# A change to a kernel

A Trainium2 kernel in raw Bass. Each change is traced through the code before it is run; then its result is given, and at the end why.

## The inputs

From the reference program:

~~~python
kernel_name = 'mk_seq_postln_d2_jaxref_r8_b38f14'
~~~

The reference program's inputs, by name, type and shape:

~~~text
L0_attn_x: float32 [1, 2048, 128]
L0_attn_w_qkv: float32 [3072, 128]
L0_attn_w_out: float32 [128, 1024]
L0_ffn_W1: float32 [128, 512]
L0_ffn_b1: float32 [512]
L0_ffn_W2: float32 [512, 128]
L0_ffn_b2: float32 [128]
L1_attn_dn_g: float32 [128]
L1_attn_dn_b: float32 [128]
L1_attn_gates_w: float32 [128, 384]
L1_attn_gates_b: float32 [384]
L1_attn_lr_w: float32 [128, 1]
L1_attn_lr_b: float32 [1]
L1_attn_out_w: float32 [128, 128]
L1_attn_out_b: float32 [128]
L1_attn_mn_g: float32 [128]
L1_attn_mn_b: float32 [128]
L1_attn_w1: float32 [128, 128]
L1_attn_b1: float32 [128]
L1_attn_w2: float32 [128, 128]
L1_attn_b2: float32 [128]
L1_ffn_routing_token: float32 [128]
L1_ffn_gamma_l: float32 [128]
L1_ffn_w1_l: float32 [64, 128]
L1_ffn_b1_l: float32 [64]
L1_ffn_w2_l: float32 [128, 64]
L1_ffn_b2_l: float32 [128]
L1_ffn_gamma_h: float32 [128]
L1_ffn_w1_h: float32 [512, 128]
L1_ffn_b1_h: float32 [512]
L1_ffn_w2_h: float32 [128, 512]
L1_ffn_b2_h: float32 [128]
~~~

## The kernel

This version passes the check below. Parts that the changes do not touch are left out, as marked.

~~~python
from contextlib import ExitStack
import numpy as np
import concourse.bass as bass
from concourse import mybir
F32 = mybir.dt.float32
F32R = mybir.dt.float32r
BF16 = mybir.dt.bfloat16
I32 = mybir.dt.int32
ALU = mybir.AluOpType
ACT = mybir.ActivationFunctionType
AX_X = mybir.AxisListType.X
P = 128
WINDOW = 32
def static(v):
    return isinstance(v, int)
def wait(eng, sem, value):
    if static(value) and value <= 0:
        return
    eng.wait_ge(sem, value)
def rope_tables(tokens, dim):
    half = dim // 2
# ... lines 22 to 38 left out
def build(nc, x, w_q, w_k, w_v, w_o, late_weights, row_vectors, kv_bias, out, late):
    T, C = x.shape
    INNER = w_v.shape[1]
    D = 64
    H = INNER // D
    NB = T // P
    G = 2
    GH = H // G
    PAIRS = GH // 2
    KEYS = 2 * WINDOW
    DV = D + 2
    SCALE = float(D) ** -0.5
    BLOCKED = -1e9
# ... lines 52 to 63 stand in the diff
    KVW = 2 * C + 1
    RSQ_LAST = 5 * TG
    VECTOR_SHARE = 1
# ... lines 67 to 101 left out
    with ExitStack() as ctx:
        scope = [ctx]
        def sb(name, shape, dt=F32):
            return scope[0].enter_context(nc.sbuf_tensor(name, shape, dt))
        def bank(name):
            return ctx.enter_context(nc.psum_tensor(name, [P, 512], F32))
        def sem(name):
            return ctx.enter_context(nc.semaphore(name))
        ident = sb("ident", [P, P])
        minus_half = sb("minus_half", [P, NB])
        r1 = sb("r1", [P, NB, C])
# ... lines 113 to 119 left out
        before = sb("before", [P, P])
# ... lines 121 to 129 left out
        cos = sb("cos", [P, T])
        sin = sb("sin", [P, T])
        wq = sb("wq", [P, INNER])
        wk = sb("wk", [P, INNER])
        x_sb = sb("x_sb", [P, NB, C])
        masks = sb("masks", [P, 2, KEYS])
# ... lines 136 to 160 stand in the diff
        scope[0] = ctx
        XA = sb("XA", [P, NB, C])
        XB = sb("XB", [P, NB, C])
        xT = sb("xT", [P, T])
# ... lines 165 to 214 left out
        low = sb("low", [P, 1])
# ... lines 216 to 227 left out
        S_banks = ctx.enter_context(nc.psum_tensor("S", [P, 2, 512], F32))
        S = S_banks[:, :, 0:PAIRS * KEYS].rearrange("p e (m k) -> p e m k", m=PAIRS)
        QK = [bank("QK0"), bank("QK1")]
        PT = bank("PT")
        VY = bank("VY")
        O_banks = ctx.enter_context(nc.psum_tensor("O", [P, 2, 512], F32))
        O_ps = O_banks[:, :, 0:PAIRS * DV].rearrange("p b (n d) -> p b n d", n=PAIRS)
        B = [S_banks[:, 0], S_banks[:, 1], QK[0][:], QK[1][:], PT[:], VY[:], O_banks[:, 0], O_banks[:, 1]]
        ld_x = [sem(f"ld_x{q}") for q in range(TG)]
        ld_ident, ld_masks, ld_wv, ld_wo = (sem("ld_" + n) for n in ("ident", "masks", "wv", "wo"))
# ... lines 238 to 243 stand in the diff
        mean_squares_done = sem("mean_squares_done")
        rms_done = sem("rms_done")
        squares_done = sem("squares_done")
        x_normalised = sem("x_normalised")
        xT_ps = sem("xT_ps")
        xT_kept = sem("xT_kept")
        scores_done = sem("scores_done")
# ... lines 251 to 255 left out
        rope_products_done = sem("rope_products_done")
        rope_done = sem("rope_done")
        xv_staged = sem("xv_staged")
        qk_zeroed = sem("qk_zeroed")
        v_ones = sem("v_ones")
        xv_split = sem("xv_split")
        wv_split = sem("wv_split")
        v_ps = sem("v_ps")
        v_kept = sem("v_kept")
        v_moved = [sem(f"v_moved{s}") for s in range(2)]
        o_ps = sem("o_ps")
        o_kept = sem("o_kept")
        oT_ps = sem("oT_ps")
        oT_done = sem("oT_done")
        y_ps = sem("y_ps")
# ... lines 271 to 277 stand in the diff
        second_roots_done = sem("second_roots_done")
        x1_ready = sem("x1_ready")
# ... lines 280 to 370 left out
        def _(sp):
            grp = lambda q: slice(GB * q, GB * q + GB)
            def load_x(q):
                sp.dma_start(x_sb[:, GB * q:GB * q + GB, :],
# ... lines 375 to 420 stand in the diff
                    c = slice(w * (u // 2 - 4), late["end"][0] if u // 2 == 3 + LATE_PIECES else w * (u // 2 - 3))
                    sp.dma_start(late_tile[:, c], late_weights[:, c]).then_inc(ld_late, 16)
                if u == 24:
                    sp.dma_start(rows[:].rearrange("p a c -> p (a c)"), row_vectors.unsqueeze(0).broadcast_to([P, 6 * C])).then_inc(ld_late, 16)
                if u == 25:
                    sp.dma_start(kv_bias_rows[:], kv_bias.unsqueeze(0).broadcast_to([P, KVW])).then_inc(ld_late, 16)
                    sp.dma_start(square_mask[:], squares_dram).then_inc(ld_late, 16)
                if u == 26:
                    sp.dma_start(before[:], before_dram).then_inc(ld_late, 16)
                    sp.dma_start(digit_units[:].rearrange("p r k -> p (r k)"),
                                 digit_dram.unsqueeze(0).broadcast_to([P, ROUNDS * DIGITS])).then_inc(ld_late, 16)
            out_v = out.rearrange("(n p) c -> p n c", p=P)
            for q in range(TG):
                sp.wait_ge(out_ready, q + 1)
                sp.wait_ge(share_done, q + 1)
                sp.dma_start(out_v[:, GB * q:GB * q + GB], XA[:, GB * q:GB * q + GB]).then_inc(stored, 16)
            sp.wait_ge(stored, 16 * TG)
# ... lines 438 to 475 stand in the diff
                wait(pe, oT_done, u - 1)
                for m in range(PAIRS):
# ... lines 478 to 495 stand in the diff
                pe.wait_ge(probsT_done, min(u + 2, UNITS))
                for m in range(PAIRS):
                    last = nc.tensor.transpose(PT[:, m * P:(m + 1) * P],
                                               o_sb[:, half(u), m].rearrange("p e d -> p (e d)"), ident[:])
                last.then_inc(oT_ps, 1)
            def project_out(u):
                pe.wait_ge(oT_done, u + 1)
                pe.wait_ge(v_kept, min(u + 6, UNITS))
# ... lines 504 to 527 stand in the diff
            for u in range(2):
                project_v(u)
            tok = lambda n: slice(n * P, (n + 1) * P)
            grp = lambda q: slice(q * 512, (q + 1) * 512)
            def to_channels(stage, q, src, arrived, count):
                t = stage * TG + q
                pe.wait_ge(arrived, count)
                wait(pe, channels_kept, t - 1)
# ... lines 536 to 542 left out
            def hidden1(q, js):
                pe.wait_ge(channels_kept, q + 1)
                for j in js:
                    n = NF * q + j
                    if q == 0:
                        pe.wait_ge((rope_products_done, rope_products_done, oT_done, r1_done)[j], (2 * UNITS, 2 * UNITS, UNITS, UNITS)[j])
                    wait(pe, hidden_kept, n - 3)
# ... lines 550 to 731 left out
            def ffn_piece(p):
                side, q = PIECES[p // PIECES_EACH]
                part = p % PIECES_EACH
                half = part % 2
# ... lines 736 to 826 left out
        def _(dve):
            count = [0]
            def chained(ins):
                count[0] += 1
# ... lines 831 to 843 stand in the diff
                wait(dve, probsT_ps, u - 1)
# ... lines 845 to 851 stand in the diff
                dve.wait_ge(o_ps, u + 1)
                wait(dve, oT_ps, u - 1)
                totals = inv_total[:, u % G].unsqueeze(3)
                nc.vector.reciprocal(totals, O_ps[:, :, :, D:D + 1]).then_inc(inverse_totals_done, 1)
# ... lines 856 to 878 stand in the diff
            def tile_aggregate(n):
                dve.wait_ge(dve_step, stats_at[n])
                count[0] += 1
                nc.vector.bn_aggr(mean_var[:, n, :], bn_parts[:, n, :]).then_inc(dve_step, 1)
                aggregate_at[n] = count[0]
            def group_root(q):
                dve.wait_ge(dve_step, aggregate_at[GB * q + GB - 1])
                nc.vector.tensor_scalar(var_eps[:, GB * q:GB * q + GB], mean_var[:, GB * q:GB * q + GB, 1], EPS, None,
                                        ALU.add).then_inc(roots_wanted, 1)
                roots[0] += 1
            def norm_request(src, q, meanwhile=lambda: None):
# ... lines 890 to 899 left out
                nc.vector.tensor_scalar(var_eps[:, GB * q:GB * q + GB], mean_var[:, GB * q:GB * q + GB, 1], EPS, None,
                                        ALU.add).then_inc(roots_wanted, 1)
                roots[0] += 1
            def standardise(dst, src, q, done, tiles=GB):
                dve.wait_ge(roots_done, roots[0] - (roots[0] - 1 - q) % TG)
                for n in range(GB * q, GB * q + tiles):
                    last = nc.vector.tensor_scalar(dst[:, n, :], src[:, n, :], mean_var[:, n, 0:1], rstd[:, n:n + 1],
                                                   ALU.subtract, ALU.mult)
                last.then_inc(done, 1)
            def normalise_x(n):
# ... lines 910 to 916 stand in the diff
            dve.wait_ge(ld_x[0], 16)
            for n in range(GB):
                last = nc.vector.tensor_tensor_reduce(out=xn[:, n, :], in0=x_sb[:, n, :], in1=x_sb[:, n, :],
# ... lines 920 to 932 stand in the diff
                if u < UNITS:
# ... lines 934 to 958 stand in the diff
            group_root(TG - 1)
            standardise(XA, r1, TG - 1, x1_ready)
            for q in range(TG):
                dve.wait_ge(ffn_ps, q + 1)
                dve.wait_ge(x1_biased, q + 1)
                nc.vector.tensor_tensor(XC[:, grp(q)], bank4(6 + q % 2), XB[:, grp(q)], ALU.add).then_inc(ffn_added, 1)
# ... lines 965 to 969 left out
            def normalised_keys(q):
                dve.wait_ge(roots_done, roots[0] - TG + q + 1)
                nc.vector.tensor_tensor(kv[:, grp(q), 0:C], kv[:, grp(q), 0:C],
                                        rstd[:, grp(q)].unsqueeze(2).broadcast_to([P, GB, C]), ALU.mult).then_inc(keys_normalised, 1)
            roots[0] += TG
            for q in range(TG):
                for n in range(GB * q, GB * q + GB):
                    dve.wait_ge(kv_ps, n + 1)
                    nc.vector.tensor_tensor(kv[:, n, 0:KVW], B[2 + n % 4][:, 0:KVW], kv_bias_rows[:], ALU.add).then_inc(kv_done, 1)
# ... lines 979 to 985 left out
            def mask_quarters(l, i):
                n = half_of(i)
                nc.vector.tensor_tensor(quarters_T[:, l, n], gram[:, n], masked(l), ALU.mult).then_inc(quarters_masked, 1)
            def invert_pairs(i):
                n = half_of(i)
                dve.wait_ge(gram_done, (i + 1) * TG // 2)
                nc.vector.tensor_tensor(squares_inv[:, n], gram[:, n], masked(NLEV + 1), ALU.mult).then_inc(dve_step, 1)
                nc.vector.tensor_tensor(squares_invT[:, n], gram[:, n], masked(NLEV), ALU.mult).then_inc(dve_step, 1)
# ... lines 994 to 1157 left out
            nc.vector.tensor_scalar(need[:], B[6][:, 0:1], -1.0, float(HEAVY), ALU.mult, ALU.add).then_inc(small_done, 1)
# ... lines 1159 to 1161 left out
            nc.vector.tensor_tensor(tied[:], tie[:], factor[:], ALU.mult).then_inc(small_done, 1)
            nc.vector.tensor_tensor(strict[:], strict[:], factor[:], ALU.mult).then_inc(small_done, 1)
# ... lines 1164 to 1166 left out
            nc.vector.tensor_tensor(sel[:], sel[:], strict[:], ALU.add).then_inc(selection_done, 1)
            for q in range(TG):
                dve.wait_ge(weighted, q + 1)
                nc.vector.tensor_tensor(XE[:, grp(q)], XE[:, grp(q)], XC[:, grp(q)], ALU.add).then_inc(combined, 1)
                dve.wait_ge(combined, q + 1)
                norm_request(XE, q, lambda: standardise(XA, XE, q - 1, out_ready, VECTOR_SHARE) if q >= 1 else None)
                nc.vector.tensor_scalar(minus_mean[:, grp(q)], mean_var[:, grp(q), 0], -1.0, None, ALU.mult).then_inc(mean_out, 1)
# ... lines 1174 to 1178 left out
        def _(act):
            def exponentials(u, e):
                act.wait_ge(max_done, 2 * u + e + 1)
                for m in range(PAIRS):
                    last = nc.scalar.activation(probs[:, u % G, m, e, :], probs[:, u % G, m, e, :], ACT.Exp, scale=-1.0,
                                                bias=negative_max[:, u % G, e, m:m + 1])
                last.then_inc(exp_done, 1)
            def keep_probsT(u):
                act.wait_ge(probsT_ps, u + 1)
                wait(act, o_ps, u - 1)
# ... lines 1189 to 1229 stand in the diff
            for n in range(GB, 2 * GB):
                squares(n)
            act.wait_ge(v_ones, 1)
# ... lines 1233 to 1236 left out
            def from_transposes(stage, q, dst, scale=None, bias=None):
                t = stage * TG + q
                act.wait_ge(channels_ps, t + 1)
                if scale is None:
                    nc.scalar.copy(dst[:, grp(q)], B[t % 2]).then_inc(channels_kept, 1)
                else:
                    nc.scalar.activation(dst[:, grp(q)], B[t % 2], ACT.Identity, bias=bias, scale=scale).then_inc(channels_kept, 1)
# ... lines 1244 to 1247 left out
            for u in range(UNITS + 3):
# ... lines 1249 to 1261 left out
                    keep_probsT(u - 1)
                if u == UNITS + 1:
# ... lines 1264 to 1274 stand in the diff
                relus(q - 1, range(NF))
            relus(TG - 1, range(NF))
            act.wait_ge(ld_late, LATE_LOADS)
            nc.scalar.mul(W["w_l1"], W["w_l1"], W["gam_l"]).then_inc(gains_folded, 1)
            nc.scalar.mul(W["w_h1"], W["w_h1"], W["gam_h"]).then_inc(gains_folded, 1)
# ... lines 1280 to 1298 left out
            for s in range(TG + 1):
                if s < TG:
                    from_transposes(2, s, khT_flat)
                if s >= 1:
# ... lines 1303 to 1306 left out
                    nc.scalar.copy(gram_across[upper, n], products[upper, :, lower]).then_inc(gram_done, 1)
# ... lines 1308 to 1377 left out
            for q in range(TG):
# ... lines 1379 to 1384 left out
                for n in range(GB * q + VECTOR_SHARE, GB * q + GB):
                    last = nc.scalar.mul(XA[:, n, :], XA[:, n, :], rstd[:, n:n + 1])
                last.then_inc(share_done, 1)
# ... lines 1388 to 1410 stand in the diff
                pool.wait_ge(squares_done, 1 if k == 1 else GB * (k - 1) + 1)
                nc.gpsimd.tensor_scalar(mean2[:, n0:n1], stat[:, n0:n1], 1.0 / C, 1e-6, ALU.mult,
                                        ALU.add).then_inc(mean_squares_done, 1)
# ... lines 1414 to 1419 stand in the diff
                by_parity = lambda t: t[:, w].rearrange("p (e m d) -> p e m d", e=2, m=PAIRS)
                last = nc.gpsimd.tensor_tensor(by_parity(wv_low), wv[:, w].rearrange("p (m e d) -> p e m d", e=2, m=PAIRS),
                                               by_parity(wv_high).bitcast(F32), ALU.subtract)
            last.then_inc(wv_split, 1)
            grp = lambda q: slice(GB * q, GB * q + GB)
# ... lines 1425 to 1428 left out
                nc.gpsimd.tensor_tensor(rstd[:, grp(q)], var_eps[:, grp(q)], minus_half[:, grp(q)], ALU.pow).then_inc(roots_done, 1)
            for u in range(UNITS):
                for q in range(2):
# ... lines 1432 to 1438 stand in the diff
            def second_root(q, op, bound):
                pool.wait_ge(roots_done, roots[0])
                v = own_variance[:, grp(q)]
                pooled(nc.gpsimd.tensor_tensor(v, mean_var[:, grp(q), 1], rstd[:, grp(q)], ALU.mult))
                pooled(nc.gpsimd.tensor_tensor(v, v, rstd[:, grp(q)], ALU.mult))
# ... lines 1444 to 1453 left out
            for q in range(TG):
                pool.wait_ge(x1_ready, q + 1)
                nc.gpsimd.tensor_tensor(XB[:, grp(q)], XA[:, grp(q)], spread(row["b_f2"]), ALU.add).then_inc(x1_biased, 1)
# ... lines 1457 to 1466 left out
            for q in range(TG):
                nc.gpsimd.tensor_tensor(XE[:, grp(q)], XA[:, grp(q)], spread(row["b_m2"]), ALU.add).then_inc(mlp_bias_added, 1)
            pool.wait_ge(mlp_bias_added, TG)
            pool.wait_ge(delta_bias_kept, 1)
            for q in range(TG):
                nc.gpsimd.tensor_tensor(XC[:, grp(q)], XA[:, grp(q)], spread(delta_bias[:]), ALU.add).then_inc(delta_bias_added, 1)
# ... lines 1473 to 1492 left out
def lay_out(inputs):
# ... lines 1494 to 1517 left out
    late, at = {}, 0
# ... lines 1519 to 1543 left out
~~~

## The check

Each version is built for the chip and then run in the instruction-level simulator with its race detector on. The run must end, and the outputs must be finite and agree with the reference within bounds. A version can fail by a data race, a semaphore race, a deadlock, NaN or inf, wrong values, a read of memory that it has not written, or a refusal by the build. The simulator fills memory that was never written with NaN and refuses most reads of bytes that still belong to an earlier tile. The race detector takes semaphore waits and drains, with what follows from them, as order. Queue order serves between TensorE's matmuls and transposes, except in the row-tile case below; on another engine it does not order a compute instruction's write after an earlier compute instruction's read, whatever the distance. It also counts as data races, when nothing orders them, two engines on one PSUM bank and 32-partition quadrant, reads included; two matmuls from different row tiles of one tiling mode into one bank and quadrant; and two Pool instructions in which different Q7 cores both read or both write the same 16 partitions, the cores being counted from each operand's start partition. A wait on an engine's compute instruction covers its earlier compute instructions. Most reads of SBUF or PSUM bytes last written under another tensor's name are refused, padding included.

## Change 1, to the kernel above

~~~diff
--- before.py
+++ after.py
@@ -52,12 +52,16 @@
     NCH = INNER // P
     UNITS = NB * G
     UG = 4 * G
-    V_SLOTS = 3
+    BT = 2 * P
+    HG = 4
+    MP = H // HG // 2
+    V_SLOTS = 4
+    XV = 8
     LATE_PIECES = 8
     LATE_LOADS = 16 * (LATE_PIECES + 5)
     TG = T // 512
     GB = NB // TG
-    XT_STEP = {2 * n - 5: n for n in range(GB, NB)}
+    XT_STEP = {2 * n - 7: n for n in range(GB, NB)}
     NF = late["b_f1"][1] - late["b_f1"][0]
     NHF = late["b_h1"][1] - late["b_h1"][0]
     LF = late["w_l1"][1] - late["w_l1"][0]
@@ -136,25 +140,30 @@
         wv = sb("wv", [P, INNER])
         wo = sb("wo", [P, NCH, C])
         xn = sb("xn", [P, NB, C])
-        xnT = sb("xnT", [P, T])
+        xnT = sb("xnT", [P, GB, P])
+        wq_high = sb("wq_high", [P, INNER], F32R)
+        wq_low = sb("wq_low", [P, INNER], F32R)
+        wk_high = sb("wk_high", [P, INNER], F32R)
+        wk_low = sb("wk_low", [P, INNER], F32R)
         wv_high = sb("wv_high", [P, INNER], F32R)
         wv_low = sb("wv_low", [P, INNER], F32R)
-        xv_high = sb("xv_high", [P, NB, P + D], F32R)
-        xv_low = sb("xv_low", [P, NB, P + D], F32R)
+        xv_high = sb("xv_high", [P, XV, 2, P], F32R)
+        xv_low = sb("xv_low", [P, XV, 2, P], F32R)
+        warm_bf = sb("warm_bf", [P, P], BF16)
         stat = sb("stat", [P, NB])
         mean2 = sb("mean2", [P, NB])
         rms = sb("rms", [P, NB])
-        t_cos = sb("t_cos", [P, G, GH, P])
-        t_sin = sb("t_sin", [P, G, GH, P])
-        t_swap = sb("t_swap", [P, G, GH, P])
-        qk = sb("qk", [P, G, GH, WINDOW + P])
-        zeros = sb("zeros", [P, PAIRS, WINDOW])
+        t_cos = sb("t_cos", [P, G, 2 * MP, BT])
+        t_sin = sb("t_sin", [P, G, 2 * MP, BT])
+        t_swap = sb("t_swap", [P, G, 2 * MP, BT])
+        qk = sb("qk", [P, HG, 2 * MP, WINDOW + BT])
+        zeros = sb("zeros", [P, MP, WINDOW])
         negative_max = sb("negative_max", [P, G, 2, PAIRS])
         inv_total = sb("inv_total", [P, G, 2, PAIRS])
         probs = sb("probs", [P, G, PAIRS, 2, KEYS])
         probsT = sb("probsT", [P, G, PAIRS, P])
-        v_own = sb("v_own", [P, V_SLOTS, 2, H // 2, DV])
-        v_before = sb("v_before", [P, 2, 2, H // 2, DV])
+        v_own = sb("v_own", [P, V_SLOTS, 2, 2, PAIRS, DV])
+        v_before = sb("v_before", [P, 2, 2, 2, PAIRS, DV])
         o_sb = sb("o_sb", [P, G, PAIRS, 2, D])
         oT = sb("oT", [P, NCH, P])
         first.close()
@@ -238,6 +247,7 @@
         ld_qk = [sem(f"ld_qk{h}") for h in range(G)]
         ld_rope = [sem(f"ld_rope{q}") for q in range(3)]
         swapped = [sem(f"swapped{g}") for g in range(G)]
+        first_keys_swapped = sem("first_keys_swapped")
         stored = sem("stored")
         dve_step = sem("dve_step")
         pool_step = sem("pool_step")
@@ -271,7 +281,11 @@
         r1_done = sem("r1_done")
         inverse_totals_done = sem("inverse_totals_done")
         k_tail_kept = sem("k_tail_kept")
-        wq_scaled = sem("wq_scaled")
+        qk_weights_high = sem("qk_weights_high")
+        wq_low_done = sem("wq_low_done")
+        wk_low_done = sem("wk_low_done")
+        x_scaled = sem("x_scaled")
+        warm_set = sem("warm_set")
         ld_late = sem("ld_late")
         roots_wanted = sem("roots_wanted")
         roots_done = sem("roots_done")
@@ -375,46 +389,48 @@
                              x[512 * q:512 * q + 512, :].rearrange("(n p) c -> p n c", p=P)).then_inc(ld_x[q], 16)
             def swap_halves(u, sides=(0, 2)):
                 sp.wait_ge(rope_products_done, 2 * u + sides[1])
-                c = slice(PAIRS * sides[0], PAIRS * sides[1])
+                c = slice(MP * sides[0], MP * sides[1])
                 for r in range(0, P, D // 2):
                     other = r ^ (D // 2)
                     sp.dma_start(t_swap[other:other + D // 2, u % G, c], t_sin[r:r + D // 2, u % G, c]).then_inc(swapped[u % G], 16)
-            def move_v(b):
+            def move_v(w):
                 sp.wait_ge(qk_zeroed, 3)
-                sp.wait_ge(v_kept, G * b + G)
-                wait(sp, o_ps, G * b - G)
-                to, own, last = v_before[:, b % 2], v_own[:, b % V_SLOTS], v_own[:, (b - 1) % V_SLOTS]
-                sp.dma_start(to[32:64], own[0:32]).then_inc(v_moved[b % 2], 16)
-                sp.dma_start(to[96:128], own[64:96]).then_inc(v_moved[b % 2], 16)
-                sp.dma_start(to[64:96, 0], own[32:64, 0]).then_inc(v_moved[b % 2], 16)
-                sp.dma_start(to[0:32, 1], own[96:128, 1]).then_inc(v_moved[b % 2], 16)
-                if b > 0:
-                    sp.dma_start(to[64:96, 1], last[32:64, 1]).then_inc(v_moved[b % 2], 16)
-                    sp.dma_start(to[0:32, 0], last[96:128, 0]).then_inc(v_moved[b % 2], 16)
+                sp.wait_ge(v_kept, 2 * w + 2)
+                wait(sp, o_ps, 2 * w - 2)
+                to, own, last = v_before[:, w % 2], v_own[:, w % V_SLOTS], v_own[:, (w - 2) % V_SLOTS]
+                sp.dma_start(to[32:64], own[0:32]).then_inc(v_moved[w % 2], 16)
+                sp.dma_start(to[96:128], own[64:96]).then_inc(v_moved[w % 2], 16)
+                sp.dma_start(to[64:96, :, 0], own[32:64, :, 0]).then_inc(v_moved[w % 2], 16)
+                sp.dma_start(to[0:32, :, 1], own[96:128, :, 1]).then_inc(v_moved[w % 2], 16)
+                sp.dma_start(to[64:96, 1, 1], own[32:64, 0, 1]).then_inc(v_moved[w % 2], 16)
+                sp.dma_start(to[0:32, 1, 0], own[96:128, 0, 0]).then_inc(v_moved[w % 2], 16)
+                if w >= 2:
+                    sp.dma_start(to[64:96, 0, 1], last[32:64, 1, 1]).then_inc(v_moved[w % 2], 16)
+                    sp.dma_start(to[0:32, 0, 0], last[96:128, 1, 0]).then_inc(v_moved[w % 2], 16)
             def load_rope(h, cols):
                 sp.dma_start(cos[:, cols], cos_dram[:, cols]).then_inc(ld_rope[h], 16)
                 sp.dma_start(sin[:, cols], sin_dram[:, cols]).then_inc(ld_rope[h], 16)
             load_x(0)
             sp.dma_start(ident[:], ident_dram).then_inc(ld_ident, 16)
-            load_rope(0, slice(0, P))
+            load_rope(0, slice(0, BT))
             sp.dma_start(wv[:], w_v).then_inc(ld_wv, 16)
-            load_rope(1, slice(P, 4 * P))
+            load_rope(1, slice(BT, 2 * BT))
             sp.dma_start(masks[:], mask_dram).then_inc(ld_masks, 16)
             load_x(1)
             swap_halves(0, (0, 1))
-            swap_halves(0, (1, 2))
+            swap_halves(1)
             sp.dma_start(wo[:], w_o.rearrange("(n p) c -> p n c", p=P)).then_inc(ld_wo, 16)
-            swap_halves(1)
             swap_halves(2)
+            load_x(2)
             for u in range(UNITS):
-                if u % G == 0:
-                    move_v(u // G)
+                if u % 2 == 0:
+                    move_v(u // 2)
                 if u + 3 < UNITS:
                     swap_halves(u + 3)
                 for q in range(1, TG):
                     if u == UG * q - 7:
                         load_rope(2, slice(512 * q, 512 * q + 512))
-                    if q > 1 and u == UG * q - 16:
+                    if q > 2 and u == UG * q - 18:
                         load_x(q)
                 if u % 2 == 1 and u // 2 in range(4, 4 + LATE_PIECES):
                     w = late["end"][0] // LATE_PIECES
@@ -438,38 +454,48 @@
         @block.tensor
         def _(pe):
             half = lambda u: u % G
-            block_of = lambda u: slice(u // G * P, u // G * P + P)
             def project_qk(u, j):
-                w = (wq, wk)[j]
+                b, g = u // HG, u % HG
+                high, low = ((wq_high, wq_low), (wk_high, wk_low))[j]
+                xs = slice(2 * b % XV, 2 * b % XV + 2)
                 wait(pe, rope_products_done, 2 * (u - 1) + j + 1)
-                for m in range(PAIRS):
-                    f = slice((PAIRS * half(u) + m) * P, (PAIRS * half(u) + m + 1) * P)
-                    last = nc.tensor.matmul(QK[j][:, m * P:(m + 1) * P], w[:, f], xnT[:, block_of(u)], start=True, stop=True)
+                for m in range(MP):
+                    f = slice((MP * g + m) * P, (MP * g + m + 1) * P)
+                    to = QK[j][:, m * BT:(m + 1) * BT]
+                    if j == 0 and m == 0:
+                        pe.wait_ge(xv_staged, max(2 * b, b + 1))
+                    nc.tensor.matmul(to, high[:, f], xv_high[:, xs, 0], start=True, stop=False)
+                    nc.tensor.matmul(to, low[:, f], xv_high[:, xs, 0], start=False, stop=False)
+                    if j == 0 and m == 0:
+                        pe.wait_ge(xv_split, max(2 * b, b + 1))
+                    last = nc.tensor.matmul(to, high[:, f], xv_low[:, xs, 0], start=False, stop=True)
                 last.then_inc(qk_ps, 1)
-            def project_v(u):
-                b = u // G
-                pe.wait_ge(xv_split, 1 + max(b - GB + 1, 0))
-                wait(pe, r1_done, u - 5)
-                wait(pe, v_kept, u)
-                pe.wait_ge(xT_kept, 1 + sum(s <= u - 2 for s in XT_STEP))
+            def project_v(v):
+                b, h = 2 * (v // 4) + v % 2, v % 4 // 2
+                pe.wait_ge(xv_split, max(b - 1, b // 2 + 1))
+                wait(pe, r1_done, v - 5)
+                wait(pe, v_kept, v)
+                pe.wait_ge(xT_kept, 2 + sum(s <= v - 2 for s in XT_STEP))
                 for e in range(2):
-                    tok = slice(D * e, D * e + P)
-                    f = slice((half(u) * 2 + e) * GH * D // 2, (half(u) * 2 + e + 1) * GH * D // 2)
+                    high, low = (t[:, b % XV].rearrange("p d t -> p (d t)")[:, D * e:D * e + P] for t in (xv_high, xv_low))
+                    f = slice((h * 2 + e) * GH * D // 2, (h * 2 + e + 1) * GH * D // 2)
                     to = VY[:, e * GH * D // 2:(e + 1) * GH * D // 2]
-                    nc.tensor.matmul(to, xv_high[:, b, tok], wv_high[:, f], start=True, stop=False)
-                    nc.tensor.matmul(to, xv_high[:, b, tok], wv_low[:, f], start=False, stop=False)
-                    last = nc.tensor.matmul(to, xv_low[:, b, tok], wv_high[:, f], start=False, stop=True)
+                    nc.tensor.matmul(to, high, wv_high[:, f], start=True, stop=False)
+                    nc.tensor.matmul(to, high, wv_low[:, f], start=False, stop=False)
+                    last = nc.tensor.matmul(to, low, wv_high[:, f], start=False, stop=True)
                 last.then_inc(v_ps, 1)
             def scores(u):
                 pe.wait_ge(rope_done, 2 * u + 2)
                 wait(pe, max_done, 2 * u)
-                for m in range(PAIRS):
+                for s in range(PAIRS):
+                    b, m = s // MP, s % MP
                     for i in range(P // WINDOW):
+                        at = P * b + WINDOW * i
                         for e in range(2):
                             r = slice(D * e, D * e + D)
-                            last = nc.tensor.matmul(S[WINDOW * i:WINDOW * i + WINDOW, e ^ (i // 2), m, :],
-                                                    qk[r, half(u), m, WINDOW * (i + 1):WINDOW * (i + 2)],
-                                                    qk[r, half(u), PAIRS + m, WINDOW * i:WINDOW * i + KEYS], start=True, stop=True)
+                            last = nc.tensor.matmul(S[WINDOW * i:WINDOW * i + WINDOW, e ^ (i // 2), s, :],
+                                                    qk[r, u % HG, m, WINDOW + at:2 * WINDOW + at],
+                                                    qk[r, u % HG, MP + m, at:at + KEYS], start=True, stop=True)
                 last.then_inc(scores_done, 1)
             def transpose_probs(u):
                 pe.wait_ge(exp_done, 2 * u + 2)
@@ -478,18 +504,19 @@
                     last = nc.tensor.transpose(PT[:, m * P:(m + 1) * P], probs[:, half(u), m].rearrange("p e k -> p (e k)"), ident[:])
                 last.then_inc(probsT_ps, 1)
             def attend(u):
-                b = u // G
+                w = u // 2
                 pe.wait_ge(probsT_done, u + 1)
-                pe.wait_ge(v_moved[b % 2], 96 * (b // 2 + 1) - 32 * (1 - b % 2))
+                pe.wait_ge(v_moved[w % 2], 96 + 128 * (w // 2))
                 wait(pe, o_kept, u)
-                for m in range(PAIRS):
+                for s in range(PAIRS):
+                    b, m = s // MP, s % MP
                     for i in range(P // WINDOW):
                         for e in range(2):
                             r = slice(D * (e ^ (i // 2)), D * (e ^ (i // 2)) + D)
-                            v = v_own[r, b % V_SLOTS, e] if i % 2 else v_before[r, b % 2, e]
-                            last = nc.tensor.matmul(O_ps[WINDOW * i:WINDOW * i + WINDOW, e, m, 0:D + 1],
-                                                    probsT[r, half(u), m, WINDOW * i:WINDOW * i + WINDOW],
-                                                    v[:, PAIRS * half(u) + m, 0:D + 1], start=True, stop=True)
+                            v = v_own[r, w % V_SLOTS, b, e] if i % 2 else v_before[r, w % 2, b, e]
+                            last = nc.tensor.matmul(O_ps[WINDOW * i:WINDOW * i + WINDOW, e, s, 0:D + 1],
+                                                    probsT[r, half(u), s, WINDOW * i:WINDOW * i + WINDOW],
+                                                    v[:, MP * (u % 2) + m, 0:D + 1], start=True, stop=True)
                 last.then_inc(o_ps, 1)
             def transpose_out(u):
                 pe.wait_ge(o_kept, u + 1)
@@ -504,24 +531,29 @@
                 if u == 0:
                     pe.wait_ge(ld_wo, 16)
                 wait(pe, r1_done, u)
-                for m in range(PAIRS):
-                    n = PAIRS * half(u) + m
-                    last = nc.tensor.matmul(VY[:, 0:C], oT[:, n, :], wo[:, n, :], start=(m == 0), stop=(m == PAIRS - 1))
+                for s in range(PAIRS):
+                    b, m = s // MP, s % MP
+                    last = nc.tensor.matmul(VY[:, P * b:P * b + P], oT[:, PAIRS * half(u) + s, :], wo[:, MP * (u % HG) + m, :],
+                                            start=(m == 0), stop=(m == MP - 1))
                 last.then_inc(y_ps, 1)
             def transpose_x(n, u):
-                pe.wait_ge(x_normalised, n + 1)
+                pe.wait_ge(x_scaled, n - GB + 1)
                 pe.wait_ge(v_kept, u + 2)
                 wait(pe, r1_done, u - 3)
                 nc.tensor.transpose(VY[:, 0:P], xn[:, n, :], ident[:]).then_inc(xT_ps, 1)
+            pe.wait_ge(warm_set, 1)
+            for _ in range(56):
+                nc.tensor.matmul(QK[0][:, 0:P], warm_bf[:], warm_bf[:], start=True, stop=True)
             pe.wait_ge(ld_ident, 16)
             pe.wait_ge(x_normalised, GB)
-            for i in range(GB):
-                last = nc.tensor.transpose(PT[:, i * P:(i + 1) * P], xn[:, i, :], ident[:])
-            last.then_inc(xT_ps, 1)
-            pe.wait_ge(xT_kept, 1)
+            for half_group, bank_of in enumerate((PT, VY)):
+                for i in range(2):
+                    last = nc.tensor.transpose(bank_of[:, i * P:(i + 1) * P], xn[:, 2 * half_group + i, :], ident[:])
+                last.then_inc(xT_ps, 1)
             for u in range(3):
-                pe.wait_ge(wq_scaled, min(u, 1) + 1)
-                pe.wait_ge(ld_qk[min(u, 1)], 32)
+                pe.wait_ge(qk_weights_high, 2 * (u // 2) + 2)
+                pe.wait_ge(wq_low_done, u // 2 + 1)
+                pe.wait_ge(wk_low_done, u // 2 + 1)
                 for j in range(2):
                     project_qk(u, j)
             pe.wait_ge(wv_split, 2)
@@ -831,13 +863,13 @@
                 ins.then_inc(dve_step, 1)
                 dve.wait_ge(dve_step, count[0])
             def rope_products(u):
-                tok = slice(u // G * P, u // G * P + P)
+                tok = slice(u // HG * BT, u // HG * BT + BT)
                 for j in range(2):
                     dve.wait_ge(qk_ps, 2 * u + j + 1)
                     wait(dve, rope_done, 2 * (u - 1))
                     for dst, table in ((t_cos, cos), (t_sin, sin)):
-                        last = nc.vector.tensor_tensor(dst[:, u % G, PAIRS * j:PAIRS * j + PAIRS], QK[j][:].rearrange("p (m t) -> p m t", m=PAIRS),
-                                                       table[:, tok].unsqueeze(1).broadcast_to([P, PAIRS, P]), ALU.mult)
+                        last = nc.vector.tensor_tensor(dst[:, u % G, MP * j:MP * j + MP], QK[j][:].rearrange("p (m t) -> p m t", m=MP),
+                                                       table[:, tok].unsqueeze(1).broadcast_to([P, MP, BT]), ALU.mult)
                     last.then_inc(rope_products_done, 1)
             def mask_scores(u):
                 dve.wait_ge(scores_done, u + 1)
@@ -845,7 +877,7 @@
                 for e in range(2):
                     for m in range(PAIRS):
                         last = nc.vector.tensor_tensor_reduce(out=probs[:, u % G, m, e, :], in0=S[:, e, m, :],
-                                                              in1=masks[:, min(u // G, 1), :], scale=-1.0, scalar=3e38, op0=ALU.add,
+                                                              in1=masks[:, 0 if u < HG and m < MP else 1, :], scale=-1.0, scalar=3e38, op0=ALU.add,
                                                               op1=ALU.min, accum_out=negative_max[:, u % G, e, m:m + 1])
                     last.then_inc(max_done, 1)
             def normalise(u):
@@ -856,23 +888,34 @@
                 dve.wait_ge(inverse_totals_done, u + 1)
                 nc.vector.tensor_tensor(o_sb[:, u % G].rearrange("p m e d -> p e m d"), O_ps[:, :, :, 0:D],
                                         totals.broadcast_to([P, 2, PAIRS, D]), ALU.mult).then_inc(o_kept, 1)
-            def split_x(n0, n1):
-                dve.wait_ge(xv_staged, 1 + max(n1 - GB, 0))
-                own = xnT[:, P * n0:P * n1].rearrange("p (n t) -> p n t", n=n1 - n0)
-                n = slice(n0, n1)
-                nc.vector.tensor_tensor(xv_low[:, n, 0:P], own, xv_high[:, n, 0:P].bitcast(F32), ALU.subtract)
-                nc.vector.tensor_tensor(xv_low[:, n, P:P + D], own[:, :, 0:D], xv_high[:, n, P:P + D].bitcast(F32),
-                                        ALU.subtract).then_inc(xv_split, 1)
+            def split_x(n):
+                dve.wait_ge(xv_staged, n - 1)
+                nc.vector.tensor_tensor(xv_low[:, n % XV], xnT[:, n % GB].unsqueeze(1).broadcast_to([P, 2, P]),
+                                        xv_high[:, n % XV].bitcast(F32), ALU.subtract).then_inc(xv_split, 1)
+            def split_first_x(h):
+                dve.wait_ge(xv_staged, h + 1)
+                n = slice(2 * h, 2 * h + 2)
+                for d in range(2):
+                    last = nc.vector.tensor_tensor(xv_low[:, n, d], (PT, VY)[h][:, 0:BT].rearrange("p (n t) -> p n t", n=2),
+                                                   xv_high[:, n, d].bitcast(F32), ALU.subtract)
+                last.then_inc(xv_split, 1)
+            def split_wq(h):
+                w = slice(h * GH * D, (h + 1) * GH * D)
+                dve.wait_ge(ld_qk[h], 32)
+                dve.wait_ge(qk_weights_high, 2 * h + 1)
+                nc.vector.scalar_tensor_tensor(wq_low[:, w], wq[:, w], SCALE, wq_high[:, w].bitcast(F32), ALU.mult,
+                                               ALU.subtract).then_inc(wq_low_done, 1)
             def residual(u):
-                b = u // G
+                b = slice(2 * (u // HG), 2 * (u // HG) + 2)
                 dve.wait_ge(y_ps, u + 1)
                 wait(dve, r1_done, u)
-                onto = x_sb if u % G == 0 else r1
-                nc.vector.tensor_tensor(r1[:, b, :], onto[:, b, :], VY[:, 0:C], ALU.add).then_inc(r1_done, 1)
+                onto = x_sb if u % HG == 0 else r1
+                nc.vector.tensor_tensor(r1[:, b, :], onto[:, b, :], VY[:, 0:BT].rearrange("p (n c) -> p n c", n=2),
+                                        ALU.add).then_inc(r1_done, 1)
             roots = [0]
             stats_at, aggregate_at = {}, {}
             def tile_statistics(n):
-                dve.wait_ge(r1_done, G * n + G)
+                dve.wait_ge(r1_done, HG * (n // 2) + HG)
                 count[0] += 1
                 nc.vector.bn_stats(bn_parts[:, n, :], r1[:, n, :]).then_inc(dve_step, 1)
                 stats_at[n] = count[0]
@@ -910,7 +953,7 @@
                 dve.wait_ge(rms_done, n // GB + 1)
                 dve.wait_ge(ld_x[n // GB], 16)
                 nc.vector.tensor_scalar(xn[:, n, :], x_sb[:, n, :], rms[:, n:n + 1], None, ALU.mult).then_inc(x_normalised, 1)
-            nc.vector.memset(v_own[:].rearrange("p s e n d -> p (s e n) d")[:, :, D:DV], 1.0).then_inc(v_ones, 1)
+            nc.vector.memset(v_own[:].rearrange("p s b e n d -> p (s b e n) d")[:, :, D:DV], 1.0).then_inc(v_ones, 1)
             grp = lambda q: slice(GB * q, GB * q + GB)
             bank4 = lambda b: B[b].rearrange("p (n c) -> p n c", n=GB)
             spread = lambda v: v.unsqueeze(1).broadcast_to([P, GB, C])
@@ -920,13 +963,15 @@
                                                       scale=1.0, scalar=0.0, op0=ALU.mult, op1=ALU.add,
                                                       accum_out=stat[:, n:n + 1])
             last.then_inc(squares_done, 1)
+            split_wq(0)
             for n in range(GB):
                 normalise_x(n)
+            split_first_x(0)
             dve.wait_ge(ld_rope[0], 32)
-            for u in range(2):
-                rope_products(u)
-            split_x(0, GB)
-            dve.wait_ge(ld_rope[1], 32)
+            rope_products(0)
+            split_wq(1)
+            rope_products(1)
+            split_first_x(1)
             rope_products(2)
             dve.wait_ge(ld_masks, 16)
             for u in range(UNITS + 4):
@@ -934,25 +979,26 @@
                     mask_scores(u)
                 if u >= 4:
                     residual(u - 4)
+                if u + 3 == HG:
+                    dve.wait_ge(ld_rope[1], 32)
                 if u + 3 < UNITS and (u + 3) % UG == 0:
                     dve.wait_ge(ld_rope[2], 32 * ((u + 3) // UG))
                 if u + 3 < UNITS:
                     rope_products(u + 3)
                 if 2 <= u < UNITS + 2:
                     normalise(u - 2)
-                if u + 1 in XT_STEP:
-                    normalise_x(XT_STEP[u + 1])
-                if u - 2 in XT_STEP:
-                    split_x(XT_STEP[u - 2], XT_STEP[u - 2] + 1)
-                if u % G == 0 and 3 <= u // G < NB + 2:
-                    tile_statistics(u // G - 3)
-                if u % G == 0 and 4 <= u // G < NB + 2:
-                    tile_aggregate(u // G - 4)
+                if u - 1 in XT_STEP:
+                    split_x(XT_STEP[u - 1])
+                if u >= 8 and u % 4 < 2:
+                    tile_statistics(2 * (u // 4 - 2) + u % 4)
+                if u >= 9 and 1 <= u % 4 < 3:
+                    tile_aggregate(2 * (u // 4 - 2) + u % 4 - 1)
                 for q in range(TG - 1):
                     if u == UG * q + 15:
                         group_root(q)
                     if u == (UNITS - 3, UNITS - 2, UNITS + 1)[q]:
                         standardise(XA, r1, q, x1_ready)
+            tile_statistics(NB - 2)
             tile_statistics(NB - 1)
             for n in range(NB - 2, NB):
                 tile_aggregate(n)
@@ -1189,41 +1235,54 @@
                 nc.scalar.copy(probsT[:, u % G], PT[:].rearrange("p (m q) -> p m q", m=PAIRS)).then_inc(probsT_done, 1)
             def keep_v(u):
                 act.wait_ge(v_ps, u + 1)
-                b, h = u // G, u % G
-                if b >= V_SLOTS:
-                    act.wait_ge(o_ps, G * (b - V_SLOTS + 1))
-                    act.wait_ge(v_moved[b % 2], 96 * ((b - 2) // 2 + 1) - 32 * (1 - b % 2))
-                nc.scalar.copy(v_own[:, b % V_SLOTS, :, PAIRS * h:PAIRS * h + PAIRS, 0:D],
+                w = u // 2
+                if w >= V_SLOTS:
+                    act.wait_ge(o_ps, 2 * (w - V_SLOTS) + 2)
+                    act.wait_ge(v_moved[w % 2], 96 + 128 * ((w - 2) // 2))
+                nc.scalar.copy(v_own[:, w % V_SLOTS, u % 2, :, :, 0:D],
                                VY[:].rearrange("p (e m d) -> p e m d", e=2, m=PAIRS)).then_inc(v_kept, 1)
             def keep_oT(u):
                 act.wait_ge(oT_ps, u + 1)
                 wait(act, y_ps, u - 1)
                 nc.scalar.copy(oT[:, PAIRS * (u % G):PAIRS * (u % G) + PAIRS, :],
                                PT[:].rearrange("p (n q) -> p n q", n=PAIRS)).then_inc(oT_done, 1)
-            def stage_x(n0, n1):
-                act.wait_ge(xT_kept, 1 + max(n1 - GB, 0))
-                own = xnT[:, P * n0:P * n1].rearrange("p (n t) -> p n t", n=n1 - n0)
-                nc.scalar.copy(xv_high[:, n0:n1, 0:P], own)
-                nc.scalar.copy(xv_high[:, n0:n1, P:P + D], own[:, :, 0:D]).then_inc(xv_staged, 1)
+            def normalise_x(n):
+                act.wait_ge(rms_done, n // GB + 1)
+                nc.scalar.mul(xn[:, n, :], x_sb[:, n, :], rms[:, n:n + 1]).then_inc(x_scaled, 1)
+            def stage_x(n):
+                act.wait_ge(xT_kept, n - 1)
+                nc.scalar.copy(xv_high[:, n % XV], xnT[:, n % GB].unsqueeze(1).broadcast_to([P, 2, P])).then_inc(xv_staged, 1)
+            def stage_first_x(h):
+                act.wait_ge(xT_ps, h + 1)
+                for d in range(2):
+                    last = nc.scalar.copy(xv_high[:, 2 * h:2 * h + 2, d], (PT, VY)[h][:, 0:BT].rearrange("p (n t) -> p n t", n=2))
+                last.then_inc(xv_staged, 1)
             def keep_xnT(n):
-                act.wait_ge(xT_ps, n - GB + 2)
-                nc.scalar.copy(xnT[:, P * n:P * n + P], VY[:, 0:P]).then_inc(xT_kept, 1)
+                act.wait_ge(xT_ps, n - 1)
+                wait(act, xv_split, n - GB - 1)
+                nc.scalar.copy(xnT[:, n % GB], VY[:, 0:P]).then_inc(xT_kept, 1)
             half = lambda t, h: t[:, h * GH * D:(h + 1) * GH * D]
+            def split_qk_weights(h):
+                act.wait_ge(ld_qk[h], 32)
+                nc.scalar.mul(half(wq_high, h), half(wq, h), SCALE).then_inc(qk_weights_high, 1)
+                nc.scalar.copy(half(wk_high, h), half(wk, h)).then_inc(qk_weights_high, 1)
             for h in range(G):
                 act.dma_start(half(wq, h), half(w_q, h)).then_inc(ld_qk[h], 16)
                 act.dma_start(half(wk, h), half(w_k, h)).then_inc(ld_qk[h], 16)
-            for h in range(G):
-                act.wait_ge(ld_qk[h], 32)
-                nc.scalar.mul(half(wq, h), half(wq, h), SCALE).then_inc(wq_scaled, 1)
-            act.wait_ge(xT_ps, 1)
-            nc.scalar.copy(xnT[:, 0:GB * P], PT[:]).then_inc(xT_kept, 1)
-            stage_x(0, GB)
+            split_qk_weights(0)
+            stage_first_x(0)
+            split_qk_weights(1)
+            stage_first_x(1)
             act.wait_ge(ld_wv, 16)
             for h in range(G):
                 w = slice(h * GH * D, (h + 1) * GH * D)
                 last = nc.scalar.copy(wv_high[:, w].rearrange("p (e m d) -> p e m d", e=2, m=PAIRS),
                                       wv[:, w].rearrange("p (m e d) -> p e m d", e=2, m=PAIRS))
             last.then_inc(wv_split, 1)
+            act.wait_ge(rope_products_done, 2)
+            for r in range(0, P, D // 2):
+                other = r ^ (D // 2)
+                act.dma_start(t_swap[other:other + D // 2, 0, MP:], t_sin[r:r + D // 2, 0, MP:]).then_inc(first_keys_swapped, 16)
             def squares(n):
                 act.wait_ge(ld_x[n // GB], 16)
                 nc.scalar.activation(xn[:, n, :], x_sb[:, n, :], ACT.Square, accum_out=stat[:, n:n + 1]).then_inc(squares_done, 1)
@@ -1264,11 +1323,13 @@
                     act.wait_ge(ld_late, LATE_LOADS)
                     relus(0, range(2))
                     from_transposes(0, 1, xT)
-                if u - 1 in XT_STEP:
-                    stage_x(XT_STEP[u - 1], XT_STEP[u - 1] + 1)
+                if u in XT_STEP:
+                    stage_x(XT_STEP[u])
+                if u + 1 in XT_STEP:
+                    normalise_x(XT_STEP[u + 1])
                 for q in range(2, TG):
-                    if UG * q - 13 <= u < UG * q - 9:
-                        squares(GB * q + u - UG * q + 13)
+                    if UG * q - 15 <= u < UG * q - 11:
+                        squares(GB * q + u - UG * q + 15)
             relus(0, range(2, NF))
             for q in range(2, TG):
                 from_transposes(0, q, xT)
@@ -1388,23 +1449,27 @@
         @block.gpsimd
         def _(pool):
             def rope_sum(u):
-                h = u % G
-                if u >= G:
-                    pool.wait_ge(scores_done, u - G + 1)
-                    pool.wait_ge(rope_done, 2 * (u - G) + 2)
-                    nc.gpsimd.tensor_tensor(qk[:, h, PAIRS:, 0:WINDOW], qk[:, h, PAIRS:, P:P + WINDOW], zeros[:],
+                h, g = u % G, u % HG
+                if u >= HG:
+                    pool.wait_ge(scores_done, u - HG + 1)
+                    pool.wait_ge(rope_done, 2 * (u - HG) + 2)
+                    nc.gpsimd.tensor_tensor(qk[:, g, MP:, 0:WINDOW], qk[:, g, MP:, BT:BT + WINDOW], zeros[:],
                                             ALU.add).then_inc(k_tail_kept, 1)
-                pool.wait_ge(rope_products_done, 2 * u + 2)
-                pool.wait_ge(swapped[h], 64 * (u // G + 1) + (64 if h == 0 else 0))
-                wait(pool, k_tail_kept, u - G + 1)
+                wait(pool, k_tail_kept, u - HG + 1)
                 for j in range(2):
-                    c = slice(PAIRS * j, PAIRS * j + PAIRS)
-                    nc.gpsimd.tensor_tensor(qk[:, h, c, WINDOW:WINDOW + P], t_cos[:, h, c], t_swap[:, h, c],
+                    if u == 0:
+                        pool.wait_ge((swapped[0], first_keys_swapped)[j], 64)
+                    elif j == 0:
+                        pool.wait_ge(rope_products_done, 2 * u + 2)
+                        pool.wait_ge(swapped[h], 64 * (u // G + 1))
+                    c = slice(MP * j, MP * j + MP)
+                    nc.gpsimd.tensor_tensor(qk[:, g, c, WINDOW:WINDOW + BT], t_cos[:, h, c], t_swap[:, h, c],
                                             ALU.add).then_inc(rope_done, 1)
+            nc.gpsimd.memset(warm_bf[:], 1.0).then_inc(warm_set, 1)
             nc.gpsimd.memset(minus_half[:], -0.5).then_inc(pool_step, 1)
-            nc.gpsimd.memset(qk[:, :, PAIRS:, 0:WINDOW], 0.0).then_inc(qk_zeroed, 1)
+            nc.gpsimd.memset(qk[:, :, MP:, 0:WINDOW], 0.0).then_inc(qk_zeroed, 1)
             nc.gpsimd.memset(zeros[:], 0.0).then_inc(qk_zeroed, 1)
-            nc.gpsimd.memset(v_before[:, 0], 0.0).then_inc(qk_zeroed, 1)
+            nc.gpsimd.memset(v_before[:], 0.0).then_inc(qk_zeroed, 1)
             pool.wait_ge(pool_step, 1)
             pool.wait_ge(qk_zeroed, 3)
             def inverse_rms(k, n0, n1):
@@ -1414,6 +1479,10 @@
                 pool.wait_ge(mean_squares_done, k)
                 nc.gpsimd.tensor_tensor(rms[:, n0:n1], mean2[:, n0:n1], minus_half[:, n0:n1], ALU.pow).then_inc(rms_done, 1)
             inverse_rms(1, 0, GB)
+            for h in range(G):
+                w = slice(h * GH * D, (h + 1) * GH * D)
+                pool.wait_ge(qk_weights_high, 2 * h + 2)
+                nc.gpsimd.tensor_tensor(wk_low[:, w], wk[:, w], wk_high[:, w].bitcast(F32), ALU.subtract).then_inc(wk_low_done, 1)
             pool.wait_ge(wv_split, 1)
             for h in range(G):
                 w = slice(h * GH * D, (h + 1) * GH * D)
@@ -1432,7 +1501,7 @@
                     if u == UG * q + 20:
                         inverse_root(q)
                 for q in range(1, TG):
-                    if u == UG * q - 6:
+                    if u == UG * q - 8:
                         inverse_rms(q + 1, GB * q, GB * q + GB)
                 rope_sum(u)
             spread = lambda v: v.unsqueeze(1).broadcast_to([P, GB, C])
~~~

### Trace

1. Inventory, in diff order.
- Constants: V_SLOTS 3→4, new BT=256, HG=4, MP=H//8, XV=8; XT_STEP keys 2n-7.
- Buffers: xnT becomes a 4-slot ring, split weights wq/wk high/low (F32R), xv_high/xv_low rings [P,8,2,P], warm_bf, t_cos/t_sin/t_swap, qk with 4 slots, v_own, v_before.
- Semaphores: first_keys_swapped, qk_weights_high, wq_low_done, wk_low_done, x_scaled, warm_set; wq_scaled goes.
- SP: swap_halves, move_v per window, rope loads, x loads moved.
- PE: project_qk with three F32R passes, project_v, scores, attend, project_out, transpose_x, warm matmuls in QK0, first transposes in PT and VY.
- DVE: rope_products, masks, splits, residual, statistics schedule.
- ACT: keep_v, stage, keep_xnT, normalise_x, weight split, key swap DMA.
- Pool: rope_sum, memsets, wk_low.

2. Sizes. PT[:, m*P] with PAIRS transposes and `PT[:].rearrange("p (m q)", m=PAIRS)` gives PAIRS=4, hence GH=8, H=16, INNER=1024, NCH=8, MP=2. UNITS=2·NB. x loads take 512 rows per q, so GB=4, TG=NB/4, UG=8. Unit u covers block pair u//4 and head group u%4. QK bank: 2×256=512 columns fits. t_cos stays 4×256 against 8×128, same bytes. qk: 4·4·288=4608 floats against 2·8·160=2560, +8 KiB. Split weights add 16 KiB. xv falls from NB·192 to 2048 floats each; xnT falls from T to 512. v_own: 4·2·2·4·66=4224 floats against 3·2·8·66=3168, +4 KiB; v_before 2·2·2·4·66=2112, same as before. With TG≥3 (NB=16 is suggested by the three-entry tuple indexed by q in range(TG-1), so TG=4): xv falls 3072→2048 twice, -8 KiB; xnT 2048→512, -6 KiB. Net about +14.3 KiB; the total cannot be formed, as lines are left out. The region closes at `first.close()` and shares space with later tensors.

3. Start-up order. Does warm_bf have its writer? `memset(warm_bf[:], 1.0).then_inc(warm_set, 1)`, PE waits 1. The warm matmuls write QK0, fp32 output, bf16 inputs. The first project_qk writes QK0 after them on PE, queue order serves. No reader in between.

4. First transposes. PT gets xn 0,1 and VY gets xn 2,3; xT_ps 1, 2. ACT stage_first_x(0) waits xT_ps 1, reads PT; DVE split_first_x(0) waits xv_staged 1, reads PT after ACT. ACT stage_first_x(1) reads VY after xT_ps 2. DVE split_first_x(1) waits xv_staged 2, reads VY. Different banks, fine. Next writer of PT: transpose_probs(0), which waits exp_done and follows scores(0). Is it ordered after split_first_x(0)? DVE mask_scores(0) increments max_done after the split on DVE, and a wait covers earlier instructions. Next writer of VY: project_v(0) waits xv_split max(-1,1)=1 only. split_first_x(1) reads VY and gives xv_split 2. project_v(0) waits: xv_split 1; xT_kept `2 + sum(s <= -2)`. What provides 2 on xT_kept? The initial copy into xnT, which incremented xT_kept, is gone. The remaining increment is keep_xnT(n), whose first n is GB=4.

5. xT_kept counts. `project_v`: `pe.wait_ge(xT_kept, 2 + sum(s <= v - 2 for s in XT_STEP))`. XT_STEP for n=4..15: keys 1,3,...,23. Increments: keep_xnT(4) gives 1, keep_xnT(5) gives 2. project_v(0) therefore waits for two keeps. When are these produced? keep_xnT(4) needs `xT_ps, n-1`=3, that is, transpose_x(4). transpose_x(n,u) waits `x_scaled n-3`, `v_kept, u + 2`. With u at least 1 (XT_STEP key for n=4 is 1), v_kept ≥ 3. v_kept comes from keep_v, which waits v_ps, from project_v. So project_v(0) would wait on xT_kept 2, which waits for transpose_x(5), which waits on v_kept ≥ 5, which waits on project_v(4).
 `for u in range(2): project_v(u)` stands before the main PE loop in program order and the PE wait is in order.

6. Could another increment of xT_kept exist in a left-out line? Other xT_kept users: stage_x waits `xT_kept, n - 1`: for n=4 it waits 3. With keep_xnT(4) supplying the increment, stage_x(4) would need count 1 if the base were 0; waiting 3 means base 2. keep_xnT(n) waits xT_ps n-1=3 with base 2, since xT_ps has two start-up increments. So the design assumes xT_kept has base 2 as well.7. Test of that base against the old code. There the supplier was `nc.scalar.copy(xnT[:, 0:GB * P], PT[:]).then_inc(xT_kept, 1)`. The old project_v waited 1+sum, the old stage_x waited 1+max(n1-GB,0), so block 4 waited 2 = one bulk copy plus keep_xnT(4). The old counts close exactly with that copy and the keeps; an unseen extra increment would have let stage_x(4) pass before keep_xnT(4). The left-out lines are unchanged, so none of them supplies the base. The diff removes the copy and the matching `pe.wait_ge(xT_kept, 1)`. Its new start-up functions increment other names: stage_first_x ends in `last.then_inc(xv_staged, 1)` and split_first_x ends in `last.then_inc(xv_split, 1)`. Nothing printed gives xT_kept a value before keep_xnT.

8. Does anything else let project_v(0) through? The waited value is `2 + sum(...)` = 2 for v=0, through `pe.wait_ge`, which is unconditional. v_kept 0 and r1_done -5 are skipped; xv_split 1 is met by split_first_x(0). Then xT_kept stands at 0. TensorE stops there. ACT's keep_v(0) stands on v_ps 1. keep_xnT(4) stands on xT_ps 3, and xT_ps stays 2, since transpose_x lies behind project_v in the PE stream. The cycle is closed.

9. Do the PE instructions before that point meet a fault first? project_qk(0): qk_weights_high 2 from ACT split_qk_weights(0), wq_low_done 1 from split_wq(0), wk_low_done 1 from Pool after inverse_rms. xv_staged max(0,1)=1, xv_split 1: blocks 0 and 1 both staged. F32R passes take F32R tiles on both sides. project_qk(1) waits rope_products_done 1 for QK0 and 2 for QK1; the increment stands on the last of the two table products. project_qk(2) needs weights half 1: f=512..767, waits qk_weights_high 4, wq_low_done 2, wk_low_done 2. DVE runs split_wq(1) before rope_products(1), supplied by ACT's split_qk_weights(1), which stands behind stage_first_x(0). That clears.

10. First units elsewhere. t_swap slot 0 in unit 0: query half by SP on swapped[0] 64, key half by ACT on first_keys_swapped 64, disjoint columns. SP swap_halves(2) rewrites slot 0 after rope_products_done 6; rope_products(2) waits rope_done 2, so rope_sum(0) is over. rope_sum(2) waits swapped[0] 128 = 64 from unit 0 plus 64. Unit 1 waits 64 on swapped[1]. wk_low reads wk and wk_high after both ACT passes. SP goes on to move_v(0), standing on v_kept 2, never reached.

11. Later rings, briefly. v_moved: w=0 gets 6·16=96, w=2 adds 128, matching `96 + 128 * (w // 2)`. qk slot u%4 is reused after scores u-4. These are consistent but lie past the stop.

12. Weighing. The missing increments of xT_kept hold TensorE at project_v(0) on every schedule; nothing before it shows an unordered access or an illegal operand. The space total is unformed and is the minor remaining risk. The forecast is a hang.

Verdict before the run: it deadlocks (chance of passing: 4 in 100).

### Result

The version deadlocked.

~~~text
DeadlockException: Deadlock detected!
simulate(): machine quiescent with 41 timeline(s) still parked — deadlock:
  core 0 I-549: parked on SemWait { wait: SyncWait { sync_type: semaphore, id: 124, ant_name: Some("xT_kept"), wait_mode: sem_ge_imm, wait_value: Some(2), wait_reg: None }, receive_overhead_ns: 29 }
  core 0 I-5837: parked on SemWait { wait: SyncWait { sync_type: semaphore, id: 125, ant_name: Some("scores_done"), wait_mode: sem_ge_imm, wait_value: Some(1), wait_reg: None }, receive_overhead_ns: 7 }
[cut]
~~~

## Trying a fix

Step 5, with steps 7 and 8, found it: I-549 is project_v(0), parked on xT_kept at 2 with no supplier. The same base stands in stage_x. Dropping it also needs xv_split 2, because split_first_x(1) still reads VY when xv_split is 1.

~~~diff
--- before.py
+++ after.py
@@ -473,8 +473,8 @@
             def project_v(v):
                 b, h = 2 * (v // 4) + v % 2, v % 4 // 2
-                pe.wait_ge(xv_split, max(b - 1, b // 2 + 1))
+                pe.wait_ge(xv_split, max(b - 1, 2))
                 wait(pe, r1_done, v - 5)
                 wait(pe, v_kept, v)
-                pe.wait_ge(xT_kept, 2 + sum(s <= v - 2 for s in XT_STEP))
+                wait(pe, xT_kept, sum(s <= v - 2 for s in XT_STEP))
                 for e in range(2):
                     high, low = (t[:, b % XV].rearrange("p d t -> p (d t)")[:, D * e:D * e + P] for t in (xv_high, xv_low))
@@ -1251,5 +1251,5 @@
                 nc.scalar.mul(xn[:, n, :], x_sb[:, n, :], rms[:, n:n + 1]).then_inc(x_scaled, 1)
             def stage_x(n):
-                act.wait_ge(xT_kept, n - 1)
+                act.wait_ge(xT_kept, n - GB + 1)
                 nc.scalar.copy(xv_high[:, n % XV], xnT[:, n % GB].unsqueeze(1).broadcast_to([P, 2, P])).then_inc(xv_staged, 1)
             def stage_first_x(h):
~~~

The counts of xT_kept now start from zero: keep_xnT(4) gives 1, which stage_x(4) wants. Waiting for xv_split 2 cannot close a cycle, since rope_products(1) before it needs only project_qk(1). It orders the VY reads before project_v(0). Left-out loop lines and faults past the first stop remain the risk; the printed ring counts agree, so a pass is likely. Chance of passing: 80 in 100.

The patched version passed the check.

The pass confirms that the xT_kept counts close from zero; the version was not run on a chip. The patch cures the deadlock. The VY hunk was not tested alone, so the race is read from code. It gives up the overlap of the first `project_v` calls with `split_first_x(1)`, which was unsafe. "with no supplier" is loose: `keep_xnT(5)` would give 2, but lies behind the wait. The forecast's waits omit xv_staged 2 in `split_first_x(1)`.

## Why change 1 failed

The rule comes from the code: an in-order stream cannot pass a wait whose increments depend on later instructions of that stream. Before the change, the bulk copy into `xnT` gave the base count on ACT, with no later TensorE instruction needed. A chip would hang too, since the semaphore arithmetic is the same.

The second rule concerns a bank that takes on a new use: its next writer must be ordered after the last read by each other engine, by its own wait or by what follows from other waits. Before the change, the start-up transposes used PT alone, so VY had no reader before `project_v(0)`. Now two engines read it. `wv_split` orders the ACT reads, because the ACT increment follows `stage_first_x(1)`. The DVE reads in `split_first_x(1)` come after `rope_products(1)`, and no printed wait of `project_v(0)` that start-up could meet covered them (this race was not run alone). The Trainium skill's page "PSUM — Partial Sum Buffer" makes such an overlap on one bank and quadrant a hardware error.

The trace in hindsight. The forecast was right. Steps 4 to 8 decided it.

One number is false. Step 2: "Net about +14.3 KiB"; its own items give 8 + 16 + 4.125 - 8 - 6 = 14.125 KiB, with `zeros` and `warm_bf` cancelling.

Step 4 noted "project_v(0) waits xv_split max(-1,1)=1 only" but never concluded that `split_first_x(1)` may still read VY. The patched version closes this with `max(b - 1, 2)`.

Step 2's NB=16 and the unprinted call of `transpose_x` in step 5 were inferred; the cycle holds without NB=16. The run shows that the build accepted the space, which settles that doubt.

To carry over. When a change removes a start-up instruction that incremented a semaphore, recount every wait on that semaphore from zero, and check that enough of the remaining increments to reach the waited count can occur without any instruction behind the wait. Where the start-up also moves to another PSUM bank, check that bank's first new writer against each engine's last read.
